# Interleaving the second half of each unit's first pair with the next pair, moving bursts to suit, and pacing the x and xn loads by PE turns

A Trainium2 kernel in raw Bass, reviewed for correctness before it was run.

## The reference

~~~python
import numpy as np
import jax
import jax.numpy as jnp
def _softmax(x, axis=-1):
    return jax.nn.softmax(x, axis=axis)
def _gelu(x):
    return jax.nn.gelu(x, approximate=True)
def _silu(x):
    return jax.nn.silu(x)
def _sigmoid(x):
    return jax.nn.sigmoid(x)
def _layernorm(x, axis=-1, eps=1e-05):
    m = jnp.mean(x, axis=axis, keepdims=True)
    v = jnp.var(x, axis=axis, keepdims=True)
    return (x - m) / jnp.sqrt(v + eps)
def _scatter_add(tgt, idx, src, axis=0):
    return tgt.at[idx].add(src)
def _segment_sum(src, seg, n):
    return jax.ops.segment_sum(src, seg, n)
kernel_name = 'mk_cond_resid_d1_seqx_r2_b8e4bc'
def setup_inputs(seed: int=0):
    np.random.seed(seed)
    _w = jnp.asarray
    def _rec_inputs():
        import jax
        import jax.numpy as jnp
        _rk = jax.random.key(seed)
        x = 7.22e-05 + 1 * jax.random.normal(jax.random.fold_in(_rk, 1), (128, 128, 512), jnp.float32)
        _lenS = 128 - jax.random.randint(jax.random.fold_in(_rk, 7), (128,), 0, max(1, 128 // 4) + 1, jnp.int32)
        _lenS2 = 128 - jax.random.randint(jax.random.fold_in(_rk, 8), (128,), 0, max(1, 128 // 4) + 1, jnp.int32)
        cond_8 = jax.random.uniform(jax.random.fold_in(_rk, 11), (128, 8), jnp.float32, 0.0, 0.999837)
        return (x, cond_8)
    x, cond_8 = _rec_inputs()
    def _L0_cond_setup():
        import jax, jax.numpy as jnp
        import numpy as np
        key = jax.random.key(seed)
        k1, k2, k3, k4, k5 = jax.random.split(key, 5)
        B, N, T, O, G = (32, 128, 512, 512, 8)
        x = jax.random.normal(k1, (B, N, T), dtype=jnp.float32)
        y = jax.random.uniform(k2, (B, G), dtype=jnp.float32)
        weight = jax.random.normal(k3, (G, O, T), dtype=jnp.float32) * (1.0 / np.sqrt(T))
        mask = jax.random.uniform(k4, (O, T), dtype=jnp.float32)
        bias = jax.random.normal(k5, (O,), dtype=jnp.float32)
        return {'x': x, 'y': y, 'weight': weight, 'mask': mask, 'bias': bias}
    _L0_cond_all = _L0_cond_setup()
    _L0_cond_in = {k: v for k, v in _L0_cond_all.items() if k in ('weight', 'mask', 'bias')}
    del _L0_cond_all
    return {'x': x, 'cond_8': cond_8, 'L0_cond_weight': _L0_cond_in['weight'], 'L0_cond_mask': _L0_cond_in['mask'], 'L0_cond_bias': _L0_cond_in['bias']}
def reference(x, cond_8, L0_cond_weight, L0_cond_mask, L0_cond_bias):
    import jax
    import jax.numpy as jnp
    def _L0_cond_ref(x, y, weight, mask, bias):
        import jax, jax.numpy as jnp
        import numpy as np
        masked_w = weight * mask[None, :, :]
        w_bot = jnp.einsum('bg,got->bot', y, masked_w)
        return jnp.einsum('bnt,bot->bno', x, w_bot) + bias
    x = x + _L0_cond_ref(x, cond_8, L0_cond_weight, L0_cond_mask, L0_cond_bias)
    return x
_drawn_inputs = setup_inputs
def setup_inputs(seed=0):
    import zlib
    import numpy as np
    out = dict(_drawn_inputs(seed))
    spreads = {}
    factors = {}
    for name, (base, spread) in spreads.items():
        noise = np.random.default_rng([zlib.crc32(name.encode()), seed]).standard_normal(out[name].shape)
        drawn = base * np.exp(spread * noise) if base else spread * noise
        out[name] = jnp.asarray(drawn.astype(out[name].dtype))
    for name, factor in factors.items():
        out[name] = (out[name] * factor).astype(out[name].dtype)
    return out
~~~

## The kernel before

This version passed the check below.

~~~python
import concourse.bass as bass
from concourse import mybir
from contextlib import ExitStack
P = 128
NB, NN, NT, NO, NG = 128, 128, 512, 512, 8
W = 32
SL = 256
SLICES = NO // SL
WINDOWS = NB // W
KT = NT // P
UNITS = WINDOWS * SLICES
GB = 2
GROUPS = W // GB
STEPS = UNITS * GROUPS
CO = 16
CS = SL // CO
BURSTS = UNITS * CS
TR = 32
TO = TR // NG
TILES = P // TR
BANK = 512
BANKS = 8
assert CS == GROUPS
XRING = 10
MASKN = 2
OUTB = 6
WARM = 7
HALF = CS // 2
EARLY = GROUPS // 2
PIECES = [(0, _g, 0, HALF) for _g in range(EARLY)] + [(0, _g, HALF, CS) for _g in range(EARLY)]
PIECES += [(0, _g, 0, CS) for _g in range(EARLY, GROUPS)]
PIECES += [(_u, _g, 0, CS) for _u in range(1, UNITS) for _g in range(GROUPS)]
LAST = len(PIECES) - 1
ENDING = ((0, 0, SL), (1, 0, SL // 2), (1, SL // 2, SL))
DONE_WITH = {(_u, _g): _m for _m, (_u, _g, _, _) in enumerate(PIECES)}
PAIRS = (LAST + 1) // 2
def bursts_in(p):
    if p < EARLY // 2:
        return {0: ((2, 8, 0, KT),),
                1: ((0, 9, 0, 2), (1, 9, 2, KT), (2, 10, 0, KT)),
                2: ((0, 11, 0, KT), (1, 12, 0, KT), (2, 13, 0, KT)),
                3: ((0, 14, 0, KT), (2, 15, 0, KT))}[p]
    b = 2 * p + 2 * CS - 26
    if p == EARLY // 2 or b >= BURSTS:
        return ()
    if halved(p):
        return ((1, b, 0, KT), (2, b + 1, 0, KT))
    return ((0, b, 0, 2), (1, b, 2, KT), (2, b + 1, 0, KT))
def halved(p):
    u, g, _, _ = PIECES[2 * p]
    return u > 0 and g == 0
IN_PAIR = [bursts_in(_p) for _p in range(PAIRS)]
PLAIN = 2 * (1 + max(_p for _p in range(PAIRS) if IN_PAIR[_p]))
IN_PAIR_OF = {_b: _p for _p in range(PAIRS) for _, _b, _, _ in IN_PAIR[_p]}
SOON = 2
def bursts_of(p):
    return sorted({b for _, b, _, _ in IN_PAIR[p]})
def done_at(m):
    return TILES * (m // 2 + 1) if m < PLAIN else TILES * PLAIN // 2 + m - PLAIN + 1
AHEAD = {1, 3, 5, 7, 8, 10, 12, 14}
OWN_X = 2 * EARLY + GROUPS - EARLY
USED = [[], []]
for _b in range(HALF):
    USED[_b % 2].append(("burst", _b))
for _p in range(PLAIN // 2):
    USED[_p % 2].append(("pair", _p))
    USED[1 - _p % 2] += [("burst", _b) for _b in bursts_of(_p)]
FORMER = {_key: (_used[_i - 1] if _i else None) for _used in USED for _i, _key in enumerate(_used)}
def on_vector(b, j):
    return j == 3 or j == 1 and b not in BY_VECTOR[:2]
def parts_of(b):
    if b % CS < CS - 1 and b != HALF - 1:
        return tuple((j, 0, GROUPS) for j in range(TILES))
    return tuple((j, at, end) for at, end in ((0, SOON), (SOON, GROUPS)) for j in range(TILES))
BY_VECTOR = (0, 1, 3)
BY_POOL = tuple(_c for _c in range(CS) if _c not in BY_VECTOR)
DONE, _count = {}, [0, 0]
for _b in range(BURSTS):
    for _j, _, _g in parts_of(_b):
        _count[on_vector(_b, _j)] += 1
        DONE[_b, _j, _g] = _count[on_vector(_b, _j)]
SLICE_END = EARLY // 2 + WINDOWS * GROUPS // 2
LOAD_W_AT = {SLICE_END - GROUPS + 2 + _c // 2 * 3 // 2: _c for _c in range(0, CS, 2)}
def cond_resid_kernel(nc: bass.Bass, x, xn, w, mask, bias, yblk, eye, out):
    fp32 = mybir.dt.float32
    bf16 = mybir.dt.bfloat16
    ALU = mybir.AluOpType
    ACT = mybir.ActivationFunctionType
    ctx = ExitStack()
    with ctx:
        def sb(name, shape, dt):
            return ctx.enter_context(nc.sbuf_tensor(name, shape, dt))
        def sem(name):
            return ctx.enter_context(nc.semaphore(name))
        wbot = sb("wbot", [P, CS * GROUPS * KT * GB * CO], fp32)
        sums = wbot[:, :].rearrange("p (i q k h o) -> p i q k h o", i=CS, q=GROUPS, k=KT, h=GB)
        wm = sb("wm", [P, CS, NT], fp32)
        xs = sb("xs", [P, XRING, GB, KT, NN], fp32)
        staged = sb("staged", [P, OUTB, BANK], fp32)
        mask_sb = sb("mask_sb", [P, MASKN, NT], fp32)
        bias_sb = sb("bias_sb", [P, NO], fp32)
        y_sb = sb("y_sb", [P, WINDOWS, W * TO], fp32)
        eye_sb = sb("eye_sb", [P, P // CO + 1, P], bf16)
        ones_sb = eye_sb[:, P // CO, :]
        first_mask = xs[:, 2:2 + CS // 2, :, :, :].rearrange("p a b k n -> p (a b) (k n)")
        zeros = staged[:, 0, :].bitcast(bf16)
        ps = ctx.enter_context(nc.psum_tensor("ps", [P, BANKS, BANK], fp32))
        s_zeros = sem("s_zeros")
        s_y = sem("s_y")
        s_y_rest = sem("s_y_rest")
        s_blank = sem("s_blank")
        s_eye = sem("s_eye")
        s_bias = sem("s_bias")
        s_w = [sem(f"s_w{i}") for i in range(CS)]
        s_mask = [sem(f"s_mask{i}") for i in range(CS)]
        s_mul_v = sem("s_mul_v")
        s_mul_p = sem("s_mul_p")
        s_x = [sem(f"s_x{i}") for i in range(XRING)]
        s_xn = [sem(f"s_xn{i}") for i in range(OUTB)]
        s_xb = sem("s_xb")
        s_s1 = sem("s_s1")
        s_ev_v = sem("s_ev_v")
        s_ev_a = sem("s_ev_a")
        s_s2 = sem("s_s2")
        s_turn = [sem(f"s_turn{i}") for i in range(TILES)]
        s_o = sem("s_o")
        s_out = [sem(f"s_out{i}") for i in range(OUTB)]
        block = ctx.enter_context(nc.Block())
        def tile_ready(eng, b, j):
            eng.wait_ge(s_s1, b * TILES + j + 1)
            if b >= CS:
                u, c = divmod(b, CS)
                eng.wait_ge(s_s2, done_at(DONE_WITH[u - 1, c]))
        def bank_of(b, j):
            p = IN_PAIR_OF.get(b)
            return (b % 2 if p is None else 1 - p % 2) * TILES + j
        def tile_place(b, j, first, end):
            u, c = divmod(b, CS)
            o = slice(j * TO, (j + 1) * TO)
            if u % 2:
                return sums[:, first:end, c, :, :, o].rearrange("p g k h o -> p (k h) g o")
            return sums[:, c, first:end, :, :, o].rearrange("p g k h o -> p (k h) g o")
        def tile_sums(b, j, first, end):
            return ps[:, bank_of(b, j), :].rearrange("p (a g o) -> p a g o", g=GROUPS, o=TO)[:, :, first:end, :]
        def tile_evicted(eng, b, j, end):
            eng.wait_ge(s_ev_v if on_vector(b, j) else s_ev_a, DONE[b, j, end])
        def masked(eng, s, c):
            if s == 0 and c in BY_VECTOR:
                eng.wait_ge(s_mul_v, BY_VECTOR.index(c) + 1)
            else:
                eng.wait_ge(s_mul_p, len(BY_POOL) + c + 1 if s else BY_POOL.index(c) + 1)
        def multiply_mask(eng, s, c):
            lead = LEAD[c] if s == 0 else c - c % 2
            eng.wait_ge(s_w[lead], 16 * (s + 1))
            eng.wait_ge(s_mask[lead], 16 * (s + 1))
            by = first_mask[:, c, :] if s == 0 else mask_sb[:, c % MASKN, :]
            return eng.tensor_tensor(wm[:, c, :], wm[:, c, :], by, ALU.mult)
        def plain_bank(m):
            return (m - PLAIN + PLAIN // 2 * TILES) % BANKS
        def rows_of(array, m):
            u, g, c, end = PIECES[m]
            return array[u * GROUPS + g, :, c * CO * GB:end * CO * GB]
        def staged_of(m):
            u, g, c, end = PIECES[m]
            return staged[:, m % OUTB, 0:(end - c) * CO * GB]
        def stored(eng, m):
            eng.wait_ge(s_out[m % OUTB], 16 * (m // OUTB + 1))
        @block.sync
        def _(eng):
            def load_w(s, c, count):
                if s:
                    eng.wait_ge(s_s1, ((WINDOWS * s - 1) * CS + c + count) * TILES)
                eng.dma_start(wm[:, c:c + count, :], w[s, :, c:c + count, :]).then_inc(s_w[c], 16)
                if s:
                    if c >= MASKN:
                        masked(eng, s, c - 1)
                    eng.dma_start(mask_sb[:, 0:count, :], mask[s, :, c:c + count, :]).then_inc(s_mask[c], 16)
                elif c:
                    eng.dma_start(first_mask[:, c:c + count, :], mask[s, :, c:c + count, :]).then_inc(s_mask[c], 16)
            def load_x(n):
                if n >= XRING:
                    eng.wait_ge(s_s2, done_at(DONE_WITH[divmod(n - XRING, GROUPS)]))
                elif n >= 2:
                    masked(eng, 0, n * 2 - 4)
                    masked(eng, 0, n * 2 - 3)
                u, g = divmod(n, GROUPS)
                eng.dma_start(xs[:, n % XRING, :, :, :], x[u % WINDOWS * GROUPS + g]).then_inc(s_x[n % XRING], 16)
            def load_xn(m):
                stored(eng, m - OUTB)
                eng.dma_start(staged_of(m), rows_of(xn, m)).then_inc(s_xn[m % OUTB], 16)
            for c in range(HALF):
                load_w(0, c, 1)
            load_x(0)
            load_x(1)
            load_w(0, 8, 2)
            load_x(2)
            load_x(3)
            load_w(0, 10, 2)
            load_x(4)
            load_x(5)
            load_w(0, 12, 2)
            load_x(6)
            load_x(7)
            load_w(0, 14, 2)
            for n in range(8, XRING):
                load_x(n)
            for n in range(XRING, STEPS, 2):
                m = DONE_WITH[divmod(n - XRING, GROUPS)]
                if m + 4 >= OWN_X:
                    load_xn(m + 4)
                    load_xn(m + 5)
                load_x(n)
                load_x(n + 1)
                if m // 2 in LOAD_W_AT:
                    load_w(1, LOAD_W_AT[m // 2], 2)
            for m in range(DONE_WITH[divmod(STEPS - XRING, GROUPS)] + 4, LAST + 1):
                load_xn(m)
        @block.scalar
        def _(eng):
            def evict(b):
                for j, first, end in parts_of(b):
                    if not on_vector(b, j):
                        tile_ready(eng, b, j)
                        eng.activation(tile_place(b, j, first, end), tile_sums(b, j, first, end),
                                       ACT.Copy).then_inc(s_ev_a, 1)
            def store_out(m):
                eng.wait_ge(s_o, m + 1)
                eng.dma_start(rows_of(out, m), staged_of(m)).then_inc(s_out[m % OUTB], 16)
            def store_last():
                for i, (h, o, end) in enumerate(ENDING):
                    eng.wait_ge(s_o, LAST + i + 1)
                    eng.dma_start(out[STEPS - 1, :, h * SL + o:h * SL + end],
                                  staged[:, LAST % OUTB, h * SL + o:h * SL + end]).then_inc(s_out[LAST % OUTB], 16)
            eng.dma_start(y_sb[:, 0, :], yblk[0]).then_inc(s_y, 16)
            eng.dma_start(first_mask[:, 0, :], mask[0, :, 0, :]).then_inc(s_mask[0], 16)
            eng.wait_ge(s_blank, 1)
            for j in range(TILES):
                eng.dma_start(eye_sb[j * TR:j * TR + TO, :, :].rearrange("p v t -> p (v t)").bitcast(fp32),
                              eye[j]).then_inc(s_eye, 16)
            for b in range(HALF):
                evict(b)
                if b == HALF - 3:
                    eng.dma_start(bias_sb[:, :], bass.AP(tensor=bias.tensor, offset=bias.offset,
                                                         ap=[[0, P], [1, NO]])).then_inc(s_bias, 16)
            for p in range(PLAIN // 2 + 1):
                if p == 2:
                    eng.dma_start(y_sb[:, 1:WINDOWS, :],
                                  yblk[1:WINDOWS].rearrange("w p c -> p w c")).then_inc(s_y_rest, 16)
                if p:
                    store_out(2 * p - 2)
                    store_out(2 * p - 1)
                for b in bursts_of(p):
                    evict(b)
            for m in range(PLAIN, LAST):
                store_out(m)
            store_last()
            for i in range(OUTB):
                count = len(range(i, LAST + 1, OUTB)) + (len(ENDING) - 1 if i == LAST % OUTB else 0)
                eng.wait_ge(s_out[i], 16 * count)
        @block.gpsimd
        def _(eng):
            eng.memset(eye_sb[:, :, :].rearrange("p v t -> p (v t)").bitcast(fp32), 0.0).then_inc(s_blank, 1)
            for s in range(SLICES):
                for c in range(CS) if s else BY_POOL:
                    multiply_mask(eng, s, c).then_inc(s_mul_p, 1)
        @block.vector
        def _(eng):
            def evict(b):
                for j, first, end in parts_of(b):
                    if on_vector(b, j):
                        tile_ready(eng, b, j)
                        eng.tensor_copy(tile_place(b, j, first, end), tile_sums(b, j, first, end)).then_inc(s_ev_v, 1)
            def bias_of(m):
                u, g, c, end = PIECES[m]
                o = u // WINDOWS * SL + c * CO
                width = (end - c) * CO
                return bias_sb[:, o:o + width].unsqueeze(1).to_broadcast([P, GB, width])
            def by_batch(at):
                return at.rearrange("p (b o) -> p b o", b=GB)
            def add_bias_to_x(m):
                slot = m % OUTB
                eng.wait_ge(s_xn[slot], 16 * len(range(m, OWN_X - 1, -OUTB)))
                eng.tensor_tensor(by_batch(staged_of(m)), by_batch(staged_of(m)), bias_of(m), ALU.add).then_inc(s_xb, 1)
            def add_sums(m):
                if m == 0:
                    eng.wait_ge(s_bias, 16)
                if m >= OWN_X:
                    eng.wait_ge(s_xb, m - OWN_X + 1)
                elif m >= OUTB:
                    stored(eng, m - OUTB)
                if m < LAST:
                    eng.wait_ge(s_s2, done_at(m))
                    at = by_batch(staged_of(m))
                    if m < PLAIN:
                        bank = m // 2 % 2 * TILES + m % 2 * GB
                        total = ps[:, bank:bank + GB, 0:at.shape[2]]
                    else:
                        total = by_batch(ps[:, plain_bank(m), :])
                    eng.tensor_tensor(at, total, at if m >= OWN_X else bias_of(m), ALU.add).then_inc(s_o, 1)
                    return
                for i, (h, o, end) in enumerate(ENDING):
                    at = staged_of(m)[:, h * SL + o:h * SL + end]
                    eng.wait_ge(s_s2, done_at(m + i))
                    eng.tensor_tensor(at, ps[:, plain_bank(m + i), 0:end - o], at, ALU.add).then_inc(s_o, 1)
            eng.memset(staged[:, 0, :], 0.0).then_inc(s_zeros, 1)
            multiply_mask(eng, 0, 0).then_inc(s_mul_v, 1)
            for b in range(HALF):
                if b + 1 in BY_VECTOR:
                    multiply_mask(eng, 0, b + 1).then_inc(s_mul_v, 1)
                evict(b)
            for p in range(PLAIN // 2 + 1):
                if p:
                    add_sums(2 * p - 2)
                    add_sums(2 * p - 1)
                bursts = bursts_of(p)
                for b in bursts[:1]:
                    evict(b)
                for m in (2 * p, 2 * p + 1):
                    if m >= OWN_X:
                        add_bias_to_x(m)
                for b in bursts[1:]:
                    evict(b)
            for m in range(PLAIN, LAST + 1):
                if m + 2 <= LAST:
                    add_bias_to_x(m + 2)
                add_sums(m)
        @block.tensor
        def _(eng):
            def room(key, j):
                former = FORMER[key]
                if former is None:
                    return
                kind, at = former
                if kind == "pair":
                    eng.wait_ge(s_o, 2 * at + 2)
                else:
                    tile_evicted(eng, at, j, GROUPS)
            def burst(b, step, end):
                u, c = divmod(b, CS)
                s, win = divmod(u, WINDOWS)
                own = s * SL // P + c * CO // P
                rows = [slice(j * TR, (j + 1) * TR) for j in range(TILES)]
                ahead, behind = b in AHEAD, u == 0 and b not in AHEAD
                others = [k for k in range(KT) if k != own]
                chunks = [own] + others if ahead else others + [own]
                def at(j, k):
                    return ps[:, bank_of(b, j), k * P:(k + 1) * P]
                def add_x():
                    if b == 0:
                        eng.wait_ge(s_eye, 16 * TILES)
                    for j in range(TILES):
                        if ahead:
                            room(("burst", b), j)
                        ins = eng.matmul(at(j, own), eye_sb[rows[j], c % (P // CO), :],
                                         ones_sb[rows[j], :], start=ahead, stop=behind)
                        if behind:
                            ins.then_inc(s_s1, 1)
                if step == 0:
                    if b == 0:
                        eng.wait_ge(s_y, 16)
                    if b == CS:
                        eng.wait_ge(s_y_rest, 16)
                    if win == 0:
                        masked(eng, s, c)
                    if ahead:
                        add_x()
                for k in chunks[step:end]:
                    for j in range(TILES):
                        if not ahead and k == chunks[0]:
                            room(("burst", b), j)
                        ins = eng.matmul(at(j, k), wm[rows[j], c, k * P:(k + 1) * P],
                                         y_sb[rows[j], win, :], start=not (ahead and k == own),
                                         stop=not (behind and k == own))
                        if not behind and k == chunks[-1]:
                            ins.then_inc(s_s1, 1)
                if end == KT and behind:
                    add_x()
            def group_ready(u, g, end):
                n = u * GROUPS + g
                eng.wait_ge(s_x[n % XRING], 16 * (n // XRING + 1))
                if g in (0, SOON):
                    b = u * CS + end - 1
                    soon = g == 0 and len(parts_of(b)) > TILES
                    for j in range(TILES):
                        tile_evicted(eng, b, j, SOON if soon else GROUPS)
            turns = [0]
            def turn(p, t, c, end, opening, closing, last):
                u, g, first, _ = PIECES[2 * p]
                cols = slice((c - first) * CO, (end - first) * CO)
                for k in range(KT):
                    for i in range(TILES):
                        j = (i + t) % TILES
                        rows = slice(j * TR, (j + 1) * TR)
                        gi, h = g + i // GB, i % GB
                        if opening and k == 0 and c == first:
                            room(("pair", p), i)
                        if not opening and k == 0:
                            eng.wait_ge(s_turn[i], turns[0])
                        at = sums[rows, gi, c:end, k, h, :] if u % 2 else sums[rows, c:end, gi, k, h, :]
                        ins = eng.matmul(ps[:, p % 2 * TILES + i, cols], xs[rows, (u * GROUPS + gi) % XRING, h, k, :], at,
                                         start=opening and k == 0, stop=closing and k == KT - 1)
                        if k == KT - 1:
                            ins.then_inc(s_s2 if last else s_turn[i], 1)
                turns[0] += 0 if last else 1
            def pair(p):
                u, g, c, end = PIECES[2 * p]
                first_end = HALF if halved(p) else end
                group_ready(u, g, first_end)
                group_ready(u, g + 1, first_end)
                for t in range(TILES):
                    turn(p, t, c, first_end, t == 0, t == TILES - 1, t == TILES - 1 and not halved(p))
                    for at, b, step, to in IN_PAIR[p]:
                        if at == t:
                            burst(b, step, to)
                if halved(p):
                    group_ready(u, g, end)
                    for i in range(TILES):
                        turn(p, i + TILES - 1, first_end, end, i == 0, i == TILES - 1, i == TILES - 1)
            def plain_room(m):
                i = m - PLAIN
                if i < TILES:
                    tile_evicted(eng, BURSTS - 1, i, GROUPS)
                else:
                    eng.wait_ge(s_o, PLAIN if i < BANKS else m - BANKS + 1)
                return ps[:, plain_bank(m), :]
            def plain(m):
                u, g, c, end = PIECES[m]
                group_ready(u, g, end)
                for i, (h, o, to) in enumerate(ENDING if m == LAST else ((0, 0, SL), (1, 0, SL))):
                    if m == LAST or i == 0:
                        bank = plain_room(m + i)
                    at_o = 0 if m == LAST else h * SL
                    for k in range(KT):
                        ins = eng.matmul(bank[:, at_o:at_o + to - o], xs[:, (u * GROUPS + g) % XRING, h, k, :],
                                         sums[:, g, o // CO:to // CO, k, h, :], start=(k == 0), stop=(k == KT - 1))
                    if m == LAST or h == GB - 1:
                        ins.then_inc(s_s2, 1)
            eng.wait_ge(s_zeros, 1)
            for _ in range(WARM):
                eng.matmul(ps[:, BANKS - 1, :], zeros[:, 0:P], zeros[:, 0:BANK], start=True, stop=True)
            for b in range(HALF):
                burst(b, 0, KT)
            for p in range(PLAIN // 2):
                pair(p)
            for m in range(PLAIN, LAST + 1):
                plain(m)
LEAD = {_c: _c if _c < HALF else _c - _c % 2 for _c in range(CS)}
def kernel(x, cond_8, L0_cond_weight, L0_cond_mask, L0_cond_bias):
    import numpy as np
    import concourse.bacc as bacc
    from concourse.bass_utils import run_bass_kernel_spmd
    fp32 = mybir.dt.float32
    nc = bacc.Bacc("TRN2", target_bir_lowering=False, num_devices=1, dynamic_dma_scratch_size=64)
    y = np.asarray(cond_8).T
    a = {
        "x": np.asarray(x).reshape(NB // GB, GB, NN, KT, P).transpose(0, 4, 1, 3, 2),
        "xn": np.asarray(x).reshape(NB // GB, GB, NN, SLICES, SL).transpose(3, 0, 2, 1, 4).reshape(STEPS, NN, GB * SL),
        "w": np.asarray(L0_cond_weight).reshape(NG, SLICES, CS, CO, NT).transpose(1, 3, 0, 2, 4)
        .reshape(SLICES, P, CS, NT),
        "mask": np.broadcast_to(np.asarray(L0_cond_mask).reshape(SLICES, CS, CO, 1, NT).transpose(0, 2, 3, 1, 4),
                                (SLICES, CO, NG, CS, NT)).reshape(SLICES, P, CS, NT),
        "bias": np.asarray(L0_cond_bias),
    }
    blocks = np.zeros((WINDOWS, CO, NG, GB, GROUPS, TO), y.dtype)
    for o in range(CO):
        blocks[:, o, :, :, :, o % TO] = y.reshape(NG, WINDOWS, GROUPS, GB).transpose(1, 0, 3, 2)
    a["yblk"] = blocks.reshape(WINDOWS, P, W * TO)
    eye = np.zeros((TILES, TO, P // CO + 1, P), np.uint16)
    for j in range(TILES):
        for o in range(TO):
            eye[j, o, P // CO, o::TO] = 0x3F80
            for v in range(P // CO):
                eye[j, o, v, v * CO + j * TO + o] = 0x3F80
    a["eye"] = eye.reshape(TILES, TO, (P // CO + 1) * P).view(np.float32)
    arrays, aps = {}, {}
    for name, v in a.items():
        arrays[f"in_{name}"] = v = np.ascontiguousarray(v)
        aps[name] = nc.dram_tensor(f"in_{name}", v.shape, mybir.dt.from_np(v.dtype), kind="ExternalInput").ap()
    out = nc.dram_tensor("out", (STEPS, NN, GB * SL), fp32, kind="ExternalOutput").ap()
    cond_resid_kernel(nc, aps["x"], aps["xn"], aps["w"], aps["mask"], aps["bias"], aps["yblk"], aps["eye"], out)
    r = run_bass_kernel_spmd(nc, [arrays], core_ids=[0])
    got = r.results[0]["out"].reshape(SLICES, NB // GB, NN, GB, SL)
    full = np.ascontiguousarray(got.transpose(1, 3, 2, 0, 4)).reshape(NB, NN, NO)
    first = got[0, :EARLY].reshape(EARLY, NN, 2, GB, SL // 2).transpose(0, 3, 1, 2, 4)
    full[:EARLY * GB, :, :SL] = first.reshape(EARLY * GB, NN, SL)
    return full
~~~

## The change

The first pair of every unit from 1 on is computed in two column halves, because its second half must wait for the unit's last burst to be evicted. The change runs that second half turn by turn with the following pair, so the tensor engine has other matmuls between dependent turns. The bursts that sat in the following pair move to the two pairs after it, and the last paired piece moves one pair later. The sync engine spreads its x and xn loads over the turns of a pair, and the scalar engine evicts a pair's first burst between its two stores.

~~~diff
--- before.py
+++ after.py
@@ -39,19 +39,27 @@
         return {0: ((2, 8, 0, KT),),
                 1: ((0, 9, 0, 2), (1, 9, 2, KT), (2, 10, 0, KT)),
                 2: ((0, 11, 0, KT), (1, 12, 0, KT), (2, 13, 0, KT)),
                 3: ((0, 14, 0, KT), (2, 15, 0, KT))}[p]
+    u, g, _, _ = PIECES[2 * p]
+    if p == EARLY // 2 or (p > EARLY and u == UNITS - 1 and g):
+        return ()
     b = 2 * p + 2 * CS - 26
-    if p == EARLY // 2 or b >= BURSTS:
-        return ()
     if halved(p):
         return ((1, b, 0, KT), (2, b + 1, 0, KT))
+    if u and g == 2:
+        return ()
+    if u and g in (4, 6):
+        b -= 2 if g == 4 else 1
+        return ((0, b, 0, KT), (1, b + 1, 0, KT), (2, b + 2, 0, KT))
     return ((0, b, 0, 2), (1, b, 2, KT), (2, b + 1, 0, KT))
 def halved(p):
     u, g, _, _ = PIECES[2 * p]
     return u > 0 and g == 0
+def turns_by(p, t):
+    return sum(2 * TILES - 1 if halved(q) else TILES - 1 for q in range(p)) + t + 1
 IN_PAIR = [bursts_in(_p) for _p in range(PAIRS)]
-PLAIN = 2 * (1 + max(_p for _p in range(PAIRS) if IN_PAIR[_p]))
+PLAIN = 2 * (2 + max(_p for _p in range(PAIRS) if IN_PAIR[_p]))
 IN_PAIR_OF = {_b: _p for _p in range(PAIRS) for _, _b, _, _ in IN_PAIR[_p]}
 SOON = 2
 def bursts_of(p):
     return sorted({b for _, b, _, _ in IN_PAIR[p]})
@@ -205,12 +213,20 @@
             for n in range(8, XRING):
                 load_x(n)
             for n in range(XRING, STEPS, 2):
                 m = DONE_WITH[divmod(n - XRING, GROUPS)]
+                step = 2 if m + 2 < PLAIN and halved(m // 2 + 1) else 1
                 if m + 4 >= OWN_X:
                     load_xn(m + 4)
+                if m + 2 < PLAIN:
+                    eng.wait_ge(s_turn[0], turns_by(m // 2 + 1, 0))
+                load_x(n)
+                if m + 2 < PLAIN:
+                    eng.wait_ge(s_turn[0], turns_by(m // 2 + 1, step))
+                if m + 4 >= OWN_X:
                     load_xn(m + 5)
-                load_x(n)
+                if m + 2 < PLAIN:
+                    eng.wait_ge(s_turn[0], turns_by(m // 2 + 1, 2 * step))
                 load_x(n + 1)
                 if m // 2 in LOAD_W_AT:
                     load_w(1, LOAD_W_AT[m // 2], 2)
             for m in range(DONE_WITH[divmod(STEPS - XRING, GROUPS)] + 4, LAST + 1):
@@ -245,12 +261,16 @@
             for p in range(PLAIN // 2 + 1):
                 if p == 2:
                     eng.dma_start(y_sb[:, 1:WINDOWS, :],
                                   yblk[1:WINDOWS].rearrange("w p c -> p w c")).then_inc(s_y_rest, 16)
+                bursts = bursts_of(p)
                 if p:
                     store_out(2 * p - 2)
+                for b in bursts[:1]:
+                    evict(b)
+                if p:
                     store_out(2 * p - 1)
-                for b in bursts_of(p):
+                for b in bursts[1:]:
                     evict(b)
             for m in range(PLAIN, LAST):
                 store_out(m)
             store_last()
@@ -383,40 +403,49 @@
                     soon = g == 0 and len(parts_of(b)) > TILES
                     for j in range(TILES):
                         tile_evicted(eng, b, j, SOON if soon else GROUPS)
             turns = [0]
-            def turn(p, t, c, end, opening, closing, last):
-                u, g, first, _ = PIECES[2 * p]
+            def turn(p, t, c, end, at):
+                u, g, first, whole = PIECES[2 * p]
                 cols = slice((c - first) * CO, (end - first) * CO)
+                opening, closing = at == 0, at == TILES - 1
+                last = closing and end == whole
                 for k in range(KT):
                     for i in range(TILES):
                         j = (i + t) % TILES
                         rows = slice(j * TR, (j + 1) * TR)
                         gi, h = g + i // GB, i % GB
                         if opening and k == 0 and c == first:
                             room(("pair", p), i)
                         if not opening and k == 0:
-                            eng.wait_ge(s_turn[i], turns[0])
-                        at = sums[rows, gi, c:end, k, h, :] if u % 2 else sums[rows, c:end, gi, k, h, :]
-                        ins = eng.matmul(ps[:, p % 2 * TILES + i, cols], xs[rows, (u * GROUPS + gi) % XRING, h, k, :], at,
-                                         start=opening and k == 0, stop=closing and k == KT - 1)
+                            eng.wait_ge(s_turn[i], turns[p])
+                        here = sums[rows, gi, c:end, k, h, :] if u % 2 else sums[rows, c:end, gi, k, h, :]
+                        ins = eng.matmul(ps[:, p % 2 * TILES + i, cols], xs[rows, (u * GROUPS + gi) % XRING, h, k, :],
+                                         here, start=opening and k == 0, stop=closing and k == KT - 1)
                         if k == KT - 1:
                             ins.then_inc(s_s2 if last else s_turn[i], 1)
-                turns[0] += 0 if last else 1
-            def pair(p):
+                if not last:
+                    made[0] += 1
+                    turns[p] = made[0]
+            made, turns = [0], {}
+            def pair(p, halves):
                 u, g, c, end = PIECES[2 * p]
                 first_end = HALF if halved(p) else end
-                group_ready(u, g, first_end)
-                group_ready(u, g + 1, first_end)
+                if halves:
+                    group_ready(u, g - 2, end)
+                else:
+                    group_ready(u, g, first_end)
+                    group_ready(u, g + 1, first_end)
                 for t in range(TILES):
-                    turn(p, t, c, first_end, t == 0, t == TILES - 1, t == TILES - 1 and not halved(p))
+                    if halves:
+                        turn(p - 1, t + TILES - 1, HALF, CS, t)
+                        if t == 0:
+                            group_ready(u, g, first_end)
+                            group_ready(u, g + 1, first_end)
+                    turn(p, t, c, first_end, t)
                     for at, b, step, to in IN_PAIR[p]:
                         if at == t:
                             burst(b, step, to)
-                if halved(p):
-                    group_ready(u, g, end)
-                    for i in range(TILES):
-                        turn(p, i + TILES - 1, first_end, end, i == 0, i == TILES - 1, i == TILES - 1)
             def plain_room(m):
                 i = m - PLAIN
                 if i < TILES:
                     tile_evicted(eng, BURSTS - 1, i, GROUPS)
@@ -440,9 +469,9 @@
                 eng.matmul(ps[:, BANKS - 1, :], zeros[:, 0:P], zeros[:, 0:BANK], start=True, stop=True)
             for b in range(HALF):
                 burst(b, 0, KT)
             for p in range(PLAIN // 2):
-                pair(p)
+                pair(p, p > 0 and halved(p - 1))
             for m in range(PLAIN, LAST + 1):
                 plain(m)
 LEAD = {_c: _c if _c < HALF else _c - _c % 2 for _c in range(CS)}
 def kernel(x, cond_8, L0_cond_weight, L0_cond_mask, L0_cond_bias):
~~~

## The check

The check is the build for the chip, then a run in the instruction-level simulator with its race detector on. The run must end, and the outputs must be finite and agree with the reference within bounds. The ways it can end:

A. it passes
B. a data race: two accesses to the same memory (SBUF, PSUM or DRAM) that nothing orders, a PSUM bank conflict among them
C. a semaphore race: a wait that different increments can meet, or an increment or clear that is not ordered with a wait and can change what the wait sees
D. deadlock or hang: instructions wait on each other for ever, whether the build finds the cycle, the simulator stops, or the run times out
E. NaN or inf turns up in an output or on the way
F. wrong values: finite, but they differ from the reference by more than the check allows
G. a read of memory that was never written or still holds another tile's data, or an access out of bounds
H. the build refuses the kernel: no space, an operand or instruction that the hardware rules do not allow, or a check of the builder such as low-precision accumulation
I. the chip stops the program with an error

## The review, before the run

**Schedule.** `PIECES` has 136 entries, so `LAST` is 135. Halved pairs are 12, 20, …, 60. Pair 13 has no bursts; pair 14 takes 32–34, pair 15 takes 35–37, and pair 16 resumes at 38. The pattern repeats, and pair 60 takes 126 and 127. Every burst appears once, in order, so `DONE` still matches the eviction order. The last pair with bursts is 60, so `PLAIN` goes from 122 to 124.

**s_s2.** A halved pair h now finishes inside pair h+1. `turn(p - 1, …, t)` precedes `turn(p, …, t)`, so pair h's four increments still come before those of pair h+1. `done_at` holds.

**s_turn.** Each wait uses `turns[p]`, the count after that pair's own latest non-last turn. Two turns' increments can be outstanding, but both come from PE in program order. `tile_ready` already relies on such order for `s_s1`. The second half opens at rotation 3, the same row tile per bank as the turn before it. Safe.

**Banks inside the pairs.** Pair h+1 takes banks freed by pair h's second burst (`tile_evicted`). Pair h+2 has former pair h, so it waits for `s_o >= 2h+2`. Its first burst has former pair h+1 and waits for `2h+4`. Safe.

**sums.** Burst 32 needs pair 12 done and burst 34 needs pair 13; both precede pair 14. Burst 36 needs pair 14. The late second half waits for burst `u*16+15` through `group_ready(u, g - 2, end)`. Safe.

**Deadlock.** In iteration m, SP waits for turns of pair m/2+1, whose x steps n-8 and n-7 are already loaded. The xn pieces Vector needs in that pair were issued one iteration earlier. `turns_by(61, 2)` is 214, exactly the final count. The w loads at pairs 22–32 still precede their bursts (64 in pair 30, 78 in pair 36). Scalar's evict between two stores delays nothing that the evicted burst needs. No cycle found.

**Plain pieces: least trust.** `plain_bank(m)` is `(m - 124 + 248) % 8`, so pieces 124–127 use banks 0–3. `plain_room` is unchanged:

`if i < TILES: tile_evicted(eng, BURSTS - 1, i, GROUPS)`

Before, the last pair was 60 in banks 0–3 and burst 127 was the last user of banks 4–7. The first four plain pieces took banks 4–7, so this wait was exact. Now burst 127 is still in banks 4–7, but pair 61 uses those next. The first plain pieces land in banks 0–3, last used by pair 60 and read by Vector in `add_sums(120)` (banks 0–1) and `add_sums(121)` (banks 2–3). The needed wait is `s_o >= 121` or `122`.

No other path supplies that order:
- Pair 61's room is burst 127's eviction, not `s_o`.
- `group_ready(7, 4, 16)` waits only for x step 116. That load was issued at m=114 and depends on nothing later than pair 58 and stores 112/113.
- Burst 127's evictions come at loop index 60 on Vector and Scalar; `add_sums(120)` comes at index 61.

Vector may start `add_sums(120)` only at `s_s2 >= 244`, raised by the second half's closing turn. PE then has just `turn(61, …, 3)` before the `start=True` matmul of piece 124 overwrites bank 0, columns 0–255. That is an unordered read and write of the same bytes. The Trainium skill's PSUM page says that a PE write beside a Vector read of one bank and quadrant is a collision, and that semaphores must guard it.

In time, the sixteen matmuls of that turn probably cover Vector's reads, so the values may well come out right. A detector that follows semaphores would still report the pair. Pieces 128–131 wait for `s_o >= 124`, which is right for banks 4–7.

**Numerics, shapes, uninitialised reads.** The second half writes columns 128–255 and clears bits only after the first half has closed, as before. No new operand shape appears.

Chances: A 8%, B 84%, C 3%, D 2%, E 0.5%, F 1.5%, G 0.5%, H 0.3%, I 0.2%.

Forecast: B.

## The result

The version failed with a data race.

~~~text
PsumBankConflict: PSUM bank conflict (core 0): PE WRITE(ps) and the earlier DVE READ(ps) both use PSUM bank 0, partitions 0-31, and nothing orders them: the earlier instruction is DVE instruction #495 and engine PE is only synchronized with DVE instructions through #494. Two engines may not access one 2048-byte PSUM bank within the same 32-partition quadrant at the same time, reads included and whether or not their bytes overlap (here partitions 0-127 on DVE and 0-127 on PE): the bank is one single-ported RAM per partition and the hardware does not arbitrate. On trn2 the NEFF runs to completion and NRT reports TRAINIUM_NC_ERROR_TYPE_PSUM_COLLISION (NRT_EXEC_COMPLETED_WITH_ERR, code 1004), a colliding read can return corrupted data and a colliding Activation or DVE write is mostly dropped; measured for every pairing of a PE write, an Activation read or write and a DVE read or write in one block, clean across quadrants and across banks. Order the two with a semaphore wait, or put them on different banks. (neuron-cc's scheduler fences such pairs, in a pass concourse does not run; Tile serializes the accesses to each PSUM bank.)
Prior Instruction I-3283 : DVE TensorTensor wait:S[s_s2]>=244 out=[dt.float32@staged_set:[[3072, 128], [1, 512]]] in=[dt.float32@ps_set:[[4096, 128], [512, 2], [1, 256]], dt.float32@staged_set:[[3072, 128], [1, 512]]] op=AluOpType.add  update:S[s_o]++1
Current Instruction I-11747 :  PE Matmult wait:S[s_ev_a]>=275 out=[dt.float32@ps_set:[[4096, 128], [1, 256]]] in=[dt.float32@wbot_set+8192:[[32768, 128], [128, 16], [1, 16]], dt.float32@xs_set+6144:[[10240, 128], [1, 128]]] start_tensor_calc=True stop_tensor_calc=False tile_size=(128, 128) tile_position=(0, 0) 
~~~

## The repair

A later version passed the same check. Against the failing version:

~~~diff
--- before.py
+++ after.py
@@ -447,10 +447,7 @@
                             burst(b, step, to)
             def plain_room(m):
                 i = m - PLAIN
-                if i < TILES:
-                    tile_evicted(eng, BURSTS - 1, i, GROUPS)
-                else:
-                    eng.wait_ge(s_o, PLAIN if i < BANKS else m - BANKS + 1)
+                eng.wait_ge(s_o, PLAIN - 2 if i < TILES else PLAIN if i < BANKS else m - BANKS + 1)
                 return ps[:, plain_bank(m), :]
             def plain(m):
                 u, g, c, end = PIECES[m]
~~~

## Why

**The fault.** The first four plain pieces wait for the wrong instruction before writing their banks. The change makes this so in one line, and the failing line is one it left alone:

`PLAIN = 2 * (2 + max(_p for _p in range(PAIRS) if IN_PAIR[_p]))`

`if i < TILES: tile_evicted(eng, BURSTS - 1, i, GROUPS)`

The last pair with bursts is pair 60 in both versions, holding bursts 126 and 127. `PLAIN` was 122 and becomes 124, because the second half of pair 60 now runs inside `pair(61)`.

**Before.** `plain_bank(122)` is (0 + 244) % 8 = 4. Banks 4–7 were last used by burst 127, so waiting for its eviction was exact.

**After.** `plain_bank(124)` is (0 + 248) % 8 = 0. Banks 0–3 were last written by pair 60. Vector last read them in `add_sums(120)` (banks 0 and 1) and `add_sums(121)` (banks 2 and 3). Burst 127 is in banks 4–7 and says nothing about those reads.

**The tool's message, piece by piece.**
- `wait:S[s_s2]>=244` on the Vector instruction is `done_at(120)` = 4 × 61. Its PSUM input starts at offset 0 and spans two banks, which is `add_sums(120)`.
- The matmul reads `wbot_set+8192`, which is 4 × 2048, so g = 4. It reads `xs_set+6144`, which is slot 6, and x step 116 % 10 = 6. This is piece 124 writing bank 0, columns 0–255.
- Its wait `S[s_ev_a]>=275` is the full eviction of burst 127, tile 0. Scalar makes 256 + 2 + 18 = 276 evictions, and that one is last but one.
- Counting Vector up to burst 127's last eviction gives 1 memset, 3 multiplies, 272 evictions, 120 sums and 98 bias adds. That is 494. The next is `add_sums(120)`, number 495, if the tool counts from one.

PE is therefore synchronized with Vector exactly through burst 127's eviction, which pair 61's `room` had already required. The wait in `plain_room` added nothing, and the read one instruction later stays unordered. Vector may start that read once pair 60's closing turn has raised `s_s2` to 244. PE has only `turn(61, …, 3)` left before the overwriting matmul.

**The repair.** The one changed statement is:

`eng.wait_ge(s_o, PLAIN - 2 if i < TILES else PLAIN if i < BANKS else m - BANKS + 1)`

For i < 4 it waits for `s_o >= 122`. For every piece before the last, `add_sums` raises `s_o` once, in order, so 122 means that pieces 120 and 121 have been read out. That orders PE behind both readers of banks 0–3, so it cures the race and does not merely silence the check. For banks 0 and 1 the value 121 would already be enough by the code; 122 is one step coarser.

Dropping `tile_evicted` loses nothing. Pair 61 already waited for every tile of burst 127, through `room` and through `group_ready` at g = 2. The two later thresholds are unchanged: `PLAIN` covers pair 61 in banks 4–7, and `m - BANKS + 1` covers plain pieces eight earlier. The other parts of the change (the moved bursts, `turns`, the paced loads, the split stores) play no direct part in the race, and the repair does not touch them.

**Not settled.** The tool reports one pair. By the code, pieces 125, 126 and 127 lacked the same order on banks 1, 2 and 3, but no message shows them. Whether the failing version would have produced wrong values was not run.

## On a chip

It can do harm if the two accesses overlap in time: the tool message and the Trainium skill's PSUM page ("PSUM — Partial Sum Buffer") both say the bank does not arbitrate, the run ends with a collision error, and the colliding Vector read may return wrong data. Since sixteen matmuls of pair 61's last turn stand between, overlap on a given run is a matter of timing that nothing shown measures.

## The review in hindsight

The review was right in letter and in place. The deciding step was recomputing `plain_bank` with the new `PLAIN` and then asking who last used the banks it yields: "The first plain pieces land in banks 0–3, last used by pair 60 and read by Vector in `add_sums(120)`". It did not accept an unchanged function as safe because the diff skipped it.

It then closed the side doors. Pair 61's room is an eviction, x step 116 depends on nothing late enough, and on Vector the eviction of burst 127 comes before `add_sums(120)`. The tool's #494 and #495 are those two neighbours. The wait it asked for, `s_o >= 121` or `122`, is the one the repair uses, with 122 for all four pieces.

Its remark that the values "may well come out right" is a guess about timing that no run tests; it was marked as likely and did not steer the forecast.

## What to carry to other kernels

When a change moves the boundary between two phases that share rotating PSUM banks, recompute for the first trips of the later phase which banks they take and who last read each one. A wait written for the old boundary can still be met and still order nothing that matters. Check such hand-over waits even where the diff leaves them alone. A distance of many matmuls is not an order: look for a wait on the writer's side that the reader's own completion leads to, directly or through a chain of other waits.
